# Feed-forward phase: DMA semaphores for the activation loads, residual loads and output stores, and the turnover between the two sequence halves

A Trainium2 kernel in raw Bass, reviewed for correctness before it was run.

## The reference

~~~python
import numpy as np
import jax
import jax.numpy as jnp
def _softmax(x, axis=-1):
    return jax.nn.softmax(x, axis=axis)
def _gelu(x):
    return jax.nn.gelu(x, approximate=True)
def _silu(x):
    return jax.nn.silu(x)
def _sigmoid(x):
    return jax.nn.sigmoid(x)
def _layernorm(x, axis=-1, eps=1e-05):
    m = jnp.mean(x, axis=axis, keepdims=True)
    v = jnp.var(x, axis=axis, keepdims=True)
    return (x - m) / jnp.sqrt(v + eps)
def _scatter_add(tgt, idx, src, axis=0):
    return tgt.at[idx].add(src)
def _segment_sum(src, seg, n):
    return jax.ops.segment_sum(src, seg, n)
kernel_name = 'mk_decoder_preln_d1_seqx_r2_5d5f21'
def setup_inputs(seed: int=0):
    np.random.seed(seed)
    _w = jnp.asarray
    def _rec_inputs():
        import jax
        import jax.numpy as jnp
        _rk = jax.random.key(seed)
        x = -0.0003929 + 0.9999 * jax.random.normal(jax.random.fold_in(_rk, 1), (2, 1024, 512), jnp.float32)
        _lenS = 1024 - jax.random.randint(jax.random.fold_in(_rk, 7), (2,), 0, max(1, 1024 // 4) + 1, jnp.int32)
        _lenS2 = 2048 - jax.random.randint(jax.random.fold_in(_rk, 8), (2,), 0, max(1, 2048 // 4) + 1, jnp.int32)
        _ctx_1024P = jax.random.normal(jax.random.fold_in(_rk, 11), (2, 16, 512), jnp.float32)
        _ctx_1024c = jax.random.dirichlet(jax.random.fold_in(_rk, 511), 0.3 * jnp.ones((16,), jnp.float32), (2, 2048))
        _ctx_1024t = jnp.einsum('bsk,bkd->bsd', _ctx_1024c, _ctx_1024P)
        _ctx_1024t = _ctx_1024t * jax.lax.rsqrt(jnp.mean(jnp.square(_ctx_1024t)) + 1e-12) * 0.953939
        ctx_1024 = 2.81802e-05 + 1.00001 * (_ctx_1024t + 0.3 * jax.random.normal(jax.random.fold_in(_rk, 611), (2, 2048, 512), jnp.float32))
        return (x, ctx_1024)
    x, ctx_1024 = _rec_inputs()
    def _L0_attn_setup():
        import jax, jax.numpy as jnp
        import numpy as np
        D_MODEL = 512
        N_HEADS = 16
        D_HEAD = D_MODEL // N_HEADS
        K_WIN = 8
        DILATION = 2
        EPS = 1e-06
        def _dilated_mask(N):
            i = jnp.arange(N)[:, None]
            j = jnp.arange(N)[None, :]
            diff = j - i
            return (jnp.abs(diff) <= K_WIN * DILATION) & (jnp.mod(diff, DILATION) == 0)
        key = jax.random.key(seed)
        ks = jax.random.split(key, 5)
        B, N = (2, 1024)
        s_in = 1.0 / np.sqrt(D_MODEL)
        x = jax.random.normal(ks[0], (B, N, D_MODEL), dtype=jnp.float32)
        qkv_w = jax.random.uniform(ks[1], (3 * D_MODEL, D_MODEL), dtype=jnp.float32, minval=-s_in, maxval=s_in)
        qkv_b = jax.random.uniform(ks[2], (3 * D_MODEL,), dtype=jnp.float32, minval=-s_in, maxval=s_in)
        out_w = jax.random.uniform(ks[3], (D_MODEL, D_MODEL), dtype=jnp.float32, minval=-s_in, maxval=s_in)
        out_b = jax.random.uniform(ks[4], (D_MODEL,), dtype=jnp.float32, minval=-s_in, maxval=s_in)
        return {'x': x, 'qkv_w': qkv_w, 'qkv_b': qkv_b, 'out_w': out_w, 'out_b': out_b}
    _L0_attn_all = _L0_attn_setup()
    _L0_attn_in = {k: v for k, v in _L0_attn_all.items() if k in ('qkv_w', 'qkv_b', 'out_w', 'out_b')}
    del _L0_attn_all
    def _L0_xattn_setup():
        import jax, jax.numpy as jnp
        import numpy as np
        B, L, D = (8, 1024, 512)
        key = jax.random.key(seed)
        ks = jax.random.split(key, 9)
        scale = 1.0 / np.sqrt(D)
        return {'query_source': jax.random.normal(ks[0], (B, L, D), dtype=jnp.float32), 'key_source': jax.random.normal(ks[1], (B, L, D), dtype=jnp.float32), 'value_source': jax.random.normal(ks[2], (B, L, D), dtype=jnp.float32), 'Wq': jax.random.normal(ks[3], (D, D), dtype=jnp.float32) * scale, 'bq': jnp.zeros((D,), dtype=jnp.float32), 'Wk': jax.random.normal(ks[4], (D, D), dtype=jnp.float32) * scale, 'bk': jnp.zeros((D,), dtype=jnp.float32), 'Wv': jax.random.normal(ks[5], (D, D), dtype=jnp.float32) * scale, 'bv': jnp.zeros((D,), dtype=jnp.float32)}
    _L0_xattn_all = _L0_xattn_setup()
    _L0_xattn_in = {k: v for k, v in _L0_xattn_all.items() if k in ('Wq', 'bq', 'Wk', 'bk', 'Wv', 'bv')}
    del _L0_xattn_all
    def _L0_ffn_setup():
        import jax, jax.numpy as jnp
        import numpy as np
        DIM = 512
        HIDDEN = 1536
        SCALE = 1.0 / 127.0
        def _dequant(w_int, dtype):
            return w_int.astype(dtype) * jnp.asarray(SCALE, dtype)
        key = jax.random.key(seed)
        k_x, k_g, k_u, k_d = jax.random.split(key, 4)
        x = jax.random.normal(k_x, (4, 1024, DIM), dtype=jnp.float32)
        w_gate = jax.random.randint(k_g, (HIDDEN, DIM), -127, 128, dtype=jnp.int32)
        w_up = jax.random.randint(k_u, (HIDDEN, DIM), -127, 128, dtype=jnp.int32)
        w_down = jax.random.randint(k_d, (DIM, HIDDEN), -127, 128, dtype=jnp.int32)
        return {'x': x, 'w_gate': w_gate, 'w_up': w_up, 'w_down': w_down}
    _L0_ffn_all = _L0_ffn_setup()
    _L0_ffn_in = {k: v for k, v in _L0_ffn_all.items() if k in ('w_gate', 'w_up', 'w_down')}
    del _L0_ffn_all
    return {'x': x, 'ctx_1024': ctx_1024, 'L0_attn_qkv_w': _L0_attn_in['qkv_w'], 'L0_attn_qkv_b': _L0_attn_in['qkv_b'], 'L0_attn_out_w': _L0_attn_in['out_w'], 'L0_attn_out_b': _L0_attn_in['out_b'], 'L0_xattn_Wq': _L0_xattn_in['Wq'], 'L0_xattn_bq': _L0_xattn_in['bq'], 'L0_xattn_Wk': _L0_xattn_in['Wk'], 'L0_xattn_bk': _L0_xattn_in['bk'], 'L0_xattn_Wv': _L0_xattn_in['Wv'], 'L0_xattn_bv': _L0_xattn_in['bv'], 'L0_ffn_w_gate': _L0_ffn_in['w_gate'], 'L0_ffn_w_up': _L0_ffn_in['w_up'], 'L0_ffn_w_down': _L0_ffn_in['w_down']}
def reference(x, ctx_1024, L0_attn_qkv_w, L0_attn_qkv_b, L0_attn_out_w, L0_attn_out_b, L0_xattn_Wq, L0_xattn_bq, L0_xattn_Wk, L0_xattn_bk, L0_xattn_Wv, L0_xattn_bv, L0_ffn_w_gate, L0_ffn_w_up, L0_ffn_w_down):
    import jax
    import jax.numpy as jnp
    def _L0_attn_ref(x, qkv_w, qkv_b, out_w, out_b):
        import jax, jax.numpy as jnp
        import numpy as np
        D_MODEL = 512
        N_HEADS = 16
        D_HEAD = D_MODEL // N_HEADS
        K_WIN = 8
        DILATION = 2
        EPS = 1e-06
        def _dilated_mask(N):
            i = jnp.arange(N)[:, None]
            j = jnp.arange(N)[None, :]
            diff = j - i
            return (jnp.abs(diff) <= K_WIN * DILATION) & (jnp.mod(diff, DILATION) == 0)
        B, N, D = x.shape
        qkv = x @ qkv_w.T + qkv_b
        q, k, v = jnp.split(qkv, 3, axis=-1)
        def heads(t):
            return t.reshape(B, N, N_HEADS, D_HEAD).transpose(0, 2, 1, 3)
        q, k, v = (heads(q), heads(k), heads(v))
        q = q / (jnp.linalg.norm(q, axis=-1, keepdims=True) + EPS)
        k = k / (jnp.linalg.norm(k, axis=-1, keepdims=True) + EPS)
        scale = jnp.float32(1.0)
        allowed = _dilated_mask(N)
        scores = jnp.einsum('bhnd,bhmd->bhnm', q, k) * scale
        scores = jnp.where(allowed[None, None], scores, -jnp.inf)
        attn = jax.nn.softmax(scores, axis=-1)
        out = jnp.einsum('bhnm,bhmd->bhnd', attn, v)
        out = out.transpose(0, 2, 1, 3).reshape(B, N, D)
        return out @ out_w.T + out_b
    def _L0_xattn_ref(query_source, key_source, value_source, Wq, bq, Wk, bk, Wv, bv):
        import jax, jax.numpy as jnp
        import numpy as np
        B, L, D = (8, 1024, 512)
        q = query_source @ Wq + bq
        k = key_source @ Wk + bk
        v = value_source @ Wv + bv
        scores = jnp.einsum('bqd,bkd->bqk', q, k)
        attn = jax.nn.softmax(scores, axis=-1)
        out = jnp.einsum('bqk,bkd->bqd', attn, v)
        return out
    def _L0_ffn_ref(x, w_gate, w_up, w_down):
        import jax, jax.numpy as jnp
        import numpy as np
        DIM = 512
        HIDDEN = 1536
        SCALE = 1.0 / 127.0
        def _dequant(w_int, dtype):
            return w_int.astype(dtype) * jnp.asarray(SCALE, dtype)
        wg = _dequant(w_gate, x.dtype)
        wu = _dequant(w_up, x.dtype)
        wd = _dequant(w_down, x.dtype)
        gate = jnp.einsum('bsd,hd->bsh', x, wg)
        up = jnp.einsum('bsd,hd->bsh', x, wu)
        h = jax.nn.silu(gate) * up
        return jnp.einsum('bsh,dh->bsd', h, wd)
    x = x + _L0_attn_ref(_layernorm(x, axis=-1), L0_attn_qkv_w, L0_attn_qkv_b, L0_attn_out_w, L0_attn_out_b)
    x = x + _L0_xattn_ref(_layernorm(x, axis=-1), ctx_1024, ctx_1024, L0_xattn_Wq, L0_xattn_bq, L0_xattn_Wk, L0_xattn_bk, L0_xattn_Wv, L0_xattn_bv)
    x = x + _L0_ffn_ref(_layernorm(x, axis=-1), L0_ffn_w_gate, L0_ffn_w_up, L0_ffn_w_down)
    return x
_drawn_inputs = setup_inputs
def setup_inputs(seed=0):
    import zlib
    import numpy as np
    out = dict(_drawn_inputs(seed))
    spreads = {'L0_xattn_bq': (0.0, 0.1), 'L0_xattn_bk': (0.0, 0.1), 'L0_xattn_bv': (0.0, 0.1)}
    factors = {}
    for name, (base, spread) in spreads.items():
        noise = np.random.default_rng([zlib.crc32(name.encode()), seed]).standard_normal(out[name].shape)
        drawn = base * np.exp(spread * noise) if base else spread * noise
        out[name] = jnp.asarray(drawn.astype(out[name].dtype))
    for name, factor in factors.items():
        out[name] = (out[name] * factor).astype(out[name].dtype)
    return out
~~~

## The kernel before

This version failed with a semaphore race:

~~~text
SemaphoreRace: DVE (I-4771) waits for semaphore $110 fxn_landed >= 16, which can be met by SP (I-470) (incremented it to 16) and also by SP (I-471) (incremented it to 32): on hardware the wait may pass after either.
~~~

Parts that the change does not touch are left out, as marked.

~~~python
from contextlib import ExitStack
import concourse.bass as bass
from concourse import mybir
F32 = mybir.dt.float32
F32R = mybir.dt.float32r
I32 = mybir.dt.int32
ALU = mybir.AluOpType
ACT = mybir.ActivationFunctionType
AX = mybir.AxisListType
P = 128
NB = 2
T = 2048
D = 512
DK = D // P
SEQ = 512
ST = SEQ // P
NT = T // P
HG = 4
HPG = 4
DH = 32
H = HG * HPG
HALO = 8
WIN = P + 2 * HALO
CTX = 2048
CK = CTX // P
BT = T // NB // P
FH = 1536
FK = FH // P
NPROD = 7
NIT = FK
TH = T // NB // P
LN_EPS = 1e-5
NORM_EPS = 1e-6
WSCALE = 1.0 / 127.0
NS = 2 * NB
UN = HG * ST
LATE = (7, 15)
NCHAIN = 11
NR = 4
NSTAGE = 4
NEARLY = 11
FIRST = 11
# ... lines 43 to 47 left out
def ring_uses():
# ... lines 49 to 53 left out
    for s in range(NS):
        more = s + 1 < NS
        for n in range(UN):
# ... lines 57 to 65 left out
            if n < 4:
                yield ("qk", s, 1, t)
            elif n < 8:
                yield from (("v", s, 1, m) for m in value_parts(s, n))
                if more:
                    yield ("x", s + 1, t)
                if s:
                    yield ("o", s - 1, t)
            elif n < 12:
                yield from (("v", s, 1, m) for m in value_parts(s, n))
                if more:
# ... lines 77 to 136 left out
def decoder_layer(nc, x, ctx_n, ctx_t, wqkv_t, qkv_b, wo_t, out_b, wq_t, bq, wk_t, bk, wv, bv,
                  wg_t, wu_t, wd_t, out):
    x1_dram = nc.dram_tensor("x1_scratch", [T, D], F32, kind="Internal").ap()
    x2_dram = nc.dram_tensor("x2_scratch", [T, D], F32, kind="Internal").ap()
    qp_dram = nc.dram_tensor("qp_scratch", [NT, P, D], F32, kind="Internal").ap()
    with ExitStack() as ctx:
        def sb(scope, name, shape, dt=F32):
            return scope.enter_context(nc.sbuf_tensor(name, shape, dt))
        def sem(name):
            return ctx.enter_context(nc.semaphore(name))
        score = ctx.enter_context(nc.psum_tensor("score", [P, 4, 512], F32))
        work = ctx.enter_context(nc.psum_tensor("work", [P, 4, 512], F32))
# ... lines 149 to 162 left out
def attention_phase(nc, ctx, plan, sem, score, ident, mhalf, wait_pad, q_const, work, ring, links,
                    x, wqkv_t, qkv_b, wo_t, out_b, wq_t, bq, wk_t, bk, x1_dram, qp_dram, cross):
    sb = plan.put
    PC = 2 * 2 * P
    PV = 2 * P
    PW = PC + PV
# ... lines 169 to 199 left out
    ob_row = sb("ob_row", [P, D])
    xn = sb("xn", [P, 2, D])
    over_xs = Plan(nc, plan.at)
    xs = sb("xs", [P, ST, D])
    bqp = sb("bqp", [P, DK])
    bqbk = sb("bqbk", [P, 1])
# ... lines 206 to 208 left out
    NH = 2 * ST * 2 * HPG
    NU = 2 * 2 * HPG
# ... lines 211 to 221 left out
    xin_landed = [sem(f"xin_landed{i}") for i in range(3)]
    x_v = x.rearrange("(s t p) d -> s p t d", t=ST, p=P)
    raw = over.put("w_raw", [P, 2, DK, PW])
    raw_o = over_xs.put("wo_raw", [P, DK, D])
# ... lines 226 to 247 left out
    CONSTS = 8 + HPG
# ... lines 249 to 259 left out
    KEYS, WQ, WK, SECOND, VALUES, WO = DK, DK + 1, DK + 2, DK + 3, 2 * DK + 3, 2 * DK + 4
# ... lines 261 to 271 left out
    def xn_of(key):
        return xn[:, nth_norm[key] % 2, :]
    def group(s, g):
        return s * HG + g
    def pieces(k):
        half = SEQ // 2
        return (slice(0, half), slice(half, SEQ)) if k == NS * HG - 1 else (slice(0, SEQ),)
    xs_landed = sem("xs_landed")
    st1_done, ag1_done, ve1_done, pw1_done, rstd1_done = (sem(f"{n}1_done") for n in ("st", "ag", "ve", "pw", "rstd"))
    st2_done, ag2_done, ve2_done, pw2_done, rstd2_done = (sem(f"{n}2_done") for n in ("st", "ag", "ve", "pw", "rstd"))
# ... lines 282 to 309 left out
    with nc.Block() as block:
        @block.sync
        def _(sp):
            def next_tile(k):
                sp.wait_ge(xn_done, nth_norm[(1, (k - 3) // ST, (k - 3) % ST)] + 1)
                sp.wait_ge(xin_landed[k % 3], 16 * (k // 3))
                sp.dma_start(x_in[:, k % 3, :], x_v[k // ST][:, k % ST, :]).then_inc(xin_landed[k % 3], 16)
            def store(s):
                wait_freed(sp, ("o", s, ST - 1))
                sp.dma_start(x1_v[s], xs[:]).then_inc(x1_stored, 16)
            def store_q(s):
                wait_freed(sp, ("z", s, DK - 1))
                sp.dma_start(qp_v[s], xs[:]).then_inc(qp_stored, 16)
            for t in range(3):
                sp.dma_start(x_in[:, t, :], x_v[0][:, t, :]).then_inc(xin_landed[t], 16)
            for k in range(DK):
                sp.dma_start(raw[:, 0, k, :], wqkv_v[:, 0, k, :]).then_inc(wqkv_landed[0][k], 16)
# ... lines 327 to 344 left out
            for s in range(NS):
                for k in range(ST * (s + 1) + 3, min(ST * (s + 2) + 3, ST * NS)):
                    next_tile(k)
                if not s:
                    sp.wait_ge(set_lo, WO + 1)
                    sp.dma_start(xs[:], x_v[0]).then_inc(xs_landed, 16)
                if s:
                    store(s - 1)
# ... lines 353 to 363 left out
                if s:
                    store_q(s - 1)
                    sp.wait_ge(qp_stored, 16 * s)
                    sp.wait_ge(xs_landed, 16 * s)
                    sp.dma_start(xs[:], x_v[s]).then_inc(xs_landed, 16)
            cross.load_q(sp, 2)
            for n in range(8, 12):
# ... lines 371 to 379 left out
        def _(pool):
            PL = nc.gpsimd
# ... lines 382 to 438 left out
            def out_bias(s, t):
                pool.wait_ge(xs_landed, 16 * s + 16)
                PL.tensor_tensor(xs[:, t, :], xs[:, t, :], ob_row[:], ALU.add).then_inc(xb_done, 1)
            constants(pool)
            for t in range(ST):
# ... lines 444 to 484 left out
        def _(act):
            A = nc.scalar
# ... lines 487 to 500 left out
            def norm2(s, t):
                key = (2, s, t)
                act.wait_ge(rstd2_done, s * ST + t + 1)
                free_buffer(key)
                A.activation(xn_of(key), xs[:, t, :], ACT.Identity, bias=nb2[:, t:t + 1],
                             scale=rstd2[:, t:t + 1]).then_inc(xn_done, 1)
            def free_buffer(key):
# ... lines 508 to 553 left out
            def query(s, m):
                key = ("z", s, m)
                wait_filled(act, key)
                if m == 0:
                    act.wait_ge(x1_stored, 16 * s + 16)
                A.activation(xs[:, :, P * m:P * m + P], bank(key).rearrange("p (t c) -> p t c", t=ST),
                             ACT.Identity, bias=bqp[:, m:m + 1]).then_inc(act_freed, 1)
            norm1(0, 0)
# ... lines 562 to 593 left out
            for s in range(NS):
                more = s + 1 < NS
                for n in range(UN):
# ... lines 597 to 605 left out
                    if n < 4:
                        squares(s, 1, t)
                        if n == 2 and s:
                            out_hi(group(s, -1))
                    elif n < 8:
                        for m in value_parts(s, n):
                            v_tile(s, 1, m)
                        if more:
                            turned("x", s + 1, t, xt_h, x_hi)
                    elif n < 12:
                        for m in value_parts(s, n):
                            v_tile(s, 1, m)
# ... lines 618 to 681 left out
        def _(dve):
            V = nc.vector
# ... lines 684 to 695 left out
            def spread2(s, t):
# ... lines 697 to 699 left out
                V.memset(wait_pad[:, 2:3], 0.0)
                V.bn_stats(stats2[:, t, :], xs[:, t, :]).then_inc(st2_done, 1)
                dve.wait_ge(st2_done, k + 1)
                V.memset(wait_pad[:, 3:4], 0.0)
# ... lines 704 to 772 left out
            def residual(s, t):
                key = ("o", s, t)
                wait_filled(dve, key)
                dve.wait_ge(xb_done, s * ST + t + 1)
                V.tensor_tensor(xs[:, t, :], bank(key), xs[:, t, :], ALU.add).then_inc(dve_freed, 1)
                wait_freed(dve, key)
            def constant(s, t):
# ... lines 780 to 824 left out
            for s in range(NS):
                more = s + 1 < NS
                for n in range(UN):
# ... lines 828 to 845 left out
                    if n < 4:
                        qk_tile(s, 1, t)
                    elif n < 8:
                        if more:
                            turned("x", s + 1, t, xt_h, xt_l, x_hi)
                        if s:
                            residual(s - 1, t)
                    elif n < 12 and more:
                        qk_tile(s + 1, 0, t)
                    if n in (1, 2, 3, 5) and more:
# ... lines 856 to 932 left out
        def _(pe):
            PE = nc.tensor
# ... lines 935 to 1065 left out
            for s in range(NS):
                more = s + 1 < NS
                for n in range(UN):
# ... lines 1069 to 1079 left out
                    if n < 4:
                        project_qk(s, 1, t)
                    elif n < 8:
                        for m in value_parts(s, n):
                            project_v(s, 1, m)
                        if more:
                            transposes("x", s + 1, t)
                        if s:
                            project_out(s - 1, t)
                    elif n < 12:
                        for m in value_parts(s, n):
                            project_v(s, 1, m)
# ... lines 1092 to 1142 left out
def cross_programs(nc, plan, sem, score, work, ident, q_const, small, ring, links,
# ... lines 1144 to 1164 left out
    SB = CTX // 512
    NP = CK // 2
    NW = DK // 2
    AHEAD = NP // 2
# ... lines 1169 to 1171 left out
    FFN_TURNS = (3, 5, 7, 9, 11, 13)
# ... lines 1173 to 1367 left out
    V = nc.vector
# ... lines 1369 to 1451 left out
    PE = nc.tensor
# ... lines 1453 to 1469 left out
    def pe_pt(pe, g, c):
# ... lines 1471 to 1473 left out
        else:
            if c >= 2:
                pe.wait_ge(ptl_done, g * 4 + c - 1)
            elif isinstance(g, int) and g == 1:
                pe.wait_ge(ptl_done, 4)
            else:
# ... lines 1480 to 1541 left out
            tiles(pe, b, body)
        def last_turn():
            turn(NB * BT - 1)
        def last_project():
            project(NB * BT - 1)
            pe.wait_ge(x2_done, NB * BT)
        ffn.pe_rest(pe, last_turn, last_project)
    return CrossPrograms({
        "load_piece": load_piece, "load_q": load_q, "sync": sync_program, "pool": pool_program,
        "act_split": act_split, "act_query": lambda act, g: act_query(act, g, g % 2),
        "act_exps": lambda act, g: act_exps(act, g, g), "act_pt": lambda act, c: act_pt(act, 0, c), "act": act_program,
        "dve_split": dve_split, "dve_query": lambda dve, g: dve_query(dve, g, g % 2),
        "dve_maxima": dve_maxima, "dve_shifts": lambda dve, g: dve_shifts(dve, g, g),
        "dve_total": lambda dve, g: dve_total(dve, g, g), "dve_pt": lambda dve, c: dve_pt(dve, 0, c),
        "dve": dve_program, "pe_scores": lambda pe, g, c: pe_scores(pe, 0, g, g, c, not g),
        "pe_pt": lambda pe, c: pe_pt(pe, 0, c), "pe": pe_program})
class FfnPrograms:
    def __init__(self, **programs):
        self.sync_x, self.sync_lead, self.sync_rest, self.pool_x, self.pool_lead, self.pool_rest = (
            programs[n] for n in ("sync_x", "sync_lead", "sync_rest", "pool_x", "pool_lead", "pool_rest"))
        self.act_lead, self.act_rest, self.dve_x, self.dve_lead, self.dve_rest = (
            programs[n] for n in ("act_lead", "act_rest", "dve_x", "dve_lead", "dve_rest"))
        self.pe_turn, self.pe_rest = programs["pe_turn"], programs["pe_rest"]
def ffn_events():
    for j in range(NPROD - 1):
        yield from (("x", 0, j, 0), ("x", 0, j, 1))
    for it in range(NIT):
        def turned(*js):
            for j in js:
                if it == NIT // 2 - 1:
                    yield from (("x", 1, j, 0), ("x", 1, j, 1))
        def down(n):
            if it:
                yield ("d", it - 1, n)
        yield from (("p", it, 0, 0), ("p", it, 0, 1))
        if it % (NIT // 2) == 0:
            yield from (("x", it // (NIT // 2), NPROD - 1, 0), ("x", it // (NIT // 2), NPROD - 1, 1))
        yield from (("p", it, 0, 2), ("p", it, 0, 3))
        for n in range(3):
            yield from down(n)
            yield ("p", it, 0, 4 + n)
        yield from down(3)
        for n in range(3):
            yield ("p", it, 1, n)
            yield from down(4 + n)
        yield ("p", it, 1, 3)
        yield from turned(0)
        yield from down(7)
        yield from turned(1)
        yield ("p", it, 1, 4)
        yield from turned(2)
        yield ("p", it, 1, 5)
        yield from turned(3, 4)
        yield ("p", it, 1, 6)
        yield from turned(5)
    for n in range(TH):
        yield ("d", NIT - 1, n)
def ffn_programs(nc, plan, sem, score, work, ident, mhalf, wait_pad, wg_t, wu_t, wd_t, x2_dram, out):
    sb = plan.put
    HK = D // 2
    tn = sb("tn", [P, 3, ST, HK])
    w = sb("w_hl", [P, 3, NPROD, 2, 2 * P], F32R)
    wsum = sb("wsum", [P, 4, 2 * P])
    wd_raw = sb("wd_raw", [P, 2, D], I32)
    m1 = sb("m1", [P, SEQ])
    stage = sb("w_stage", [P, 2, DK, 2 * P])
    plan.skip(2048)
    xn = sb("fxn", [P, TH, D])
    u = sb("fu", [P, 4, SEQ])
    g = sb("fg", [P, 4, SEQ])
    wd = sb("wd_hl", [P, 2, 2, D], F32R)
    xt = sb("fxt", [P, NPROD, 2, 2, SEQ], F32R)
    hid = sb("hid", [P, 4, 2, SEQ], F32R)
    xs = sb("fx", [P, TH, D])
    plan.skip(4096)
    stats = sb("fstats", [P, TH, 6])
    mv = sb("fmv", [P, TH, 2])
    ve = sb("fve", [P, TH])
    rstd = sb("frstd", [P, TH])
    U2, U3, U4, C22 = (u[:, i, :] for i in range(4))
    HB = NIT // 2
    xn_landed = sem("fxn_landed")
    xs_landed = sem("fxs_landed")
    w_staged = [sem("wg_staged"), sem("wu_staged")]
    wd_landed = sem("wd_landed")
    st_done = sem("fst_done")
    ag_done = sem("fag_done")
    ve_done = sem("fve_done")
    rstd_done = sem("frstd_done")
    xn_done = sem("fxn_done")
    tn_done = sem("ftn_done")
    pe_done = sem("ffn_pe_done")
    xt_hi = sem("fxt_hi_done")
    xt_lo = sem("fxt_lo_done")
    w_float = sem("w_float")
    wsum_done = sem("wsum_done")
    w_hi = sem("fw_hi")
    w_lo = sem("fw_lo")
    wd_hi = sem("fwd_hi")
    wd_lo = sem("fwd_lo")
    m1_done = sem("m1_done")
    sums_done = sem("fsums_done")
    silu_done = sem("silu_done")
    hid_done = sem("hid_done")
    hidh_done = sem("hidh_done")
    hidl_done = sem("hidl_done")
    acc_done = sem("facc_done")
    stored = sem("fstored")
    x_v = x2_dram.rearrange("(s t p) d -> s p t d", t=TH, p=P)
    o_v = out.rearrange("(s t p) d -> s p t d", t=TH, p=P)
    w_v = [a.rearrange("(k p) n -> p k n", p=P) for a in (wg_t, wu_t)]
    wd_v = wd_t.rearrange("(f p) n -> p f n", p=P)
    events = list(ffn_events())
    nth_event = {key: n for n, key in enumerate(events)}
    uses = [key for key in events if key[0] == "x" or (key[0] == "p" and key[3] != 2)]
    nth_use = {key: n for n, key in enumerate(uses)}
    banks = [score[:, i, :] for i in range(4)] + [work[:, i, :] for i in range(2)]
    W_AT = (0, 2, 1, 3, 4, 5, 6)
    W_PIECE = (1, 2, 1, 2, 2, 2, 3)
    def bank(key):
        if key[0] == "p" and key[3] == 2:
            key = key[:3] + (0,)
        return banks[nth_use[key] % len(banks)]
    def wait_pe(eng, *key):
        eng.wait_ge(pe_done, nth_event[key] + 1)
    def sums_count(it, m, n):
        return 12 * it + 6 * m + n
    def wait_bank(eng, key):
        n = nth_use[key] - len(banks)
        if n < 0:
            return
        kind, a, b, c = uses[n]
        if kind == "x":
            eng.wait_ge(xt_lo, 2 * NPROD * a + 2 * b + c + 1)
        elif c:
            eng.wait_ge(sums_done, sums_count(a, b, {1: 1, 3: 2, 4: 4, 5: 5, 6: 6}[c]))
        elif b:
            eng.wait_ge(hid_done, 4 * a + 1)
        else:
            eng.wait_ge(silu_done, 4 * a + 1)
    def raw_parts(m):
        return stage[:, m, :, 0:P].rearrange("p (a k) c -> p a k c", a=2), stage[:, m, 2:4, P:2 * P]
    def w_parts(n, part):
        slot = w[:, n % 3, :, part, :]
        return slot[:, 0:2].rearrange("p a (k c) -> p a k c", c=P), slot[:, 2:6], \
            slot[:, 6].rearrange("p (k c) -> p k c", c=P)
    def down_order(it):
        return (4, 5, 6, 7, 0, 1, 2, 3) if it == NIT - 1 else tuple(range(TH))
    def load_w(sp, n):
        if n >= 2:
            sp.wait_ge(w_lo, 3 * (n - 1))
        it, m = n // 2, n % 2
        f = 2 * P * (it % HB)
        sp.dma_start(stage[:, m].bitcast(I32), w_v[m][:, :, f:f + 2 * P]).then_inc(w_staged[m], 16)
    def load_wd(sp, it):
        if it:
            sp.wait_ge(wd_lo, it)
        f = 2 * (it % HB)
        sp.dma_start(wd_raw[:], wd_v[:, f:f + 2, :]).then_inc(wd_landed, 16)
    def sync_x(sp, s=0):
        for h in range(2):
            sp.dma_start(xn[:, ST * h:ST * h + ST, :], x_v[s][:, ST * h:ST * h + ST, :]).then_inc(xn_landed, 16)
    def sync_lead(sp):
        load_w(sp, 0)
        load_w(sp, 1)
        load_wd(sp, 0)
    def sync_rest(sp):
        for h in range(2):
            sp.dma_start(xs[:, ST * h:ST * h + ST, :], x_v[0][:, ST * h:ST * h + ST, :]).then_inc(xs_landed, 16)
        load_w(sp, 2)
        load_w(sp, 3)
        for it in range(1, NIT):
            if it + 1 < NIT:
                load_w(sp, 2 * it + 2)
            load_wd(sp, it)
            if it + 1 < NIT:
                load_w(sp, 2 * it + 3)
            if it == 1:
                wait_pe(sp, "x", 0, NPROD - 1, 1)
                sp.wait_ge(xn_landed, 32)
                sync_x(sp, 1)
            if it == HB:
                for t in range(TH):
                    sp.wait_ge(acc_done, TH * (it - 1) + t + 1)
                    sp.dma_start(o_v[0][:, t], xs[:, t]).then_inc(stored, 16)
                    if t >= 2:
                        sp.wait_ge(stored, 16 * (t - 1))
                        sp.dma_start(xs[:, t - 2], x_v[1][:, t - 2]).then_inc(xs_landed, 16)
                for t in range(TH - 2, TH):
                    sp.wait_ge(stored, 16 * (t + 1))
                    sp.dma_start(xs[:, t], x_v[1][:, t]).then_inc(xs_landed, 16)
        for n, t in enumerate(down_order(NIT - 1)):
            sp.wait_ge(acc_done, TH * (NIT - 1) + n + 1)
            sp.dma_start(o_v[1][:, t], xs[:, t]).then_inc(stored, 16)
        sp.wait_ge(stored, 2 * TH * 16)
    PL = nc.gpsimd
    def pool_roots(pool, s):
        pool.wait_ge(ve_done, s + 1)
        for h in range(2):
            PL.tensor_tensor(rstd[:, ST * h:ST * h + ST], ve[:, ST * h:ST * h + ST], mhalf[:, 0:ST], ALU.pow)\
                .then_inc(rstd_done, 1)
    def pool_tokens(pool, s):
        half1, half2 = xn[:, 0:ST], xn[:, ST:TH]
        pool.wait_ge(xn_done, TH * s + TH)
        if s:
            wait_pe(pool, "x", s - 1, NPROD - 1, 1)
        PL.tensor_tensor(tn[:, 0], half2[:, :, 0:HK], half1[:, :, 0:HK], ALU.subtract).then_inc(tn_done, 1)
        pool.wait_ge(tn_done, 4 * s + 1)
        PL.tensor_tensor(tn[:, 1], half2[:, :, HK:D], tn[:, 0], ALU.subtract).then_inc(tn_done, 1)
        PL.tensor_tensor(half2[:, :, 0:HK], half2[:, :, HK:D], half2[:, :, 0:HK], ALU.subtract).then_inc(tn_done, 1)
        pool.wait_ge(tn_done, 4 * s + 2)
        PL.tensor_tensor(tn[:, 2], tn[:, 1], half1[:, :, HK:D], ALU.subtract).then_inc(tn_done, 1)
    def pool_weights(pool, n):
        m = n % 2
        pool.wait_ge(w_float, n + 1)
        if n:
            pool.wait_ge(w_lo, 3 * n - 1)
        def blk(a, k):
            return stage[:, m, 2 * k:2 * k + 2, P * a:P * a + P]
        def place(i):
            return wsum[:, i].rearrange("p (k c) -> p k c", c=P)
        PL.tensor_tensor(place(2), blk(1, 0), blk(1, 1), ALU.add).then_inc(wsum_done, 1)
        PL.tensor_tensor(place(1), blk(0, 0), blk(1, 0), ALU.subtract).then_inc(wsum_done, 1)
        pool.wait_ge(wsum_done, 4 * n + 1)
        PL.tensor_tensor(place(0), place(2), blk(0, 0), ALU.subtract).then_inc(wsum_done, 1)
        pool.wait_ge(wsum_done, 4 * n + 3)
        PL.tensor_tensor(place(3), blk(0, 1), place(0), ALU.subtract).then_inc(wsum_done, 1)
    def pool_hidden(pool, it, q):
        pool.wait_ge(hidh_done, 4 * it + q + 1)
        PL.tensor_tensor(hid[:, q, 1, :], g[:, q, :], hid[:, q, 0, :].bitcast(F32), ALU.subtract).then_inc(hidl_done, 1)
    def pool_lead(pool):
        pool_tokens(pool, 0)
        pool_weights(pool, 0)
        pool_weights(pool, 1)
    def pool_rest(pool):
        for it in range(NIT):
            if it + 1 < NIT:
                pool_weights(pool, 2 * it + 2)
            if it == HB - 3:
                pool_roots(pool, 1)
            if it == HB - 2:
                pool_tokens(pool, 1)
            pool_hidden(pool, it, 0)
            if it + 1 < NIT:
                pool_weights(pool, 2 * it + 3)
            for q in range(1, 4):
                pool_hidden(pool, it, q)
    A = nc.scalar
    def act_weights(act, n, piece):
        it, m = n // 2, n % 2
        if piece == 0:
            act.wait_ge(w_staged[m], 16 * it + 16)
            A.copy(stage[:, m], stage[:, m].bitcast(I32)).then_inc(w_float, 1)
            act.wait_ge(w_float, n + 1)
            if n >= 3:
                wait_pe(act, "p", (n - 3) // 2, (n - 3) % 2, 6)
            A.copy(w_parts(n, 0)[0], raw_parts(m)[0]).then_inc(w_hi, 1)
        elif piece == 1:
            act.wait_ge(wsum_done, 4 * n + 4)
            A.copy(w_parts(n, 0)[1], wsum[:]).then_inc(w_hi, 1)
        else:
            A.copy(w_parts(n, 0)[2], raw_parts(m)[1]).then_inc(w_hi, 1)
    def act_turned(act, s, j):
        for k in range(2):
            wait_pe(act, "x", s, j, k)
            A.copy(xt[:, j, 0, k, :], bank(("x", s, j, k))).then_inc(xt_hi, 1)
    def act_first(act, it, m):
        wait_pe(act, "p", it, m, 0)
        if it or m:
            act.wait_ge(sums_done, sums_count(it, m, 0) - 5)
        A.copy(m1[:], bank(("p", it, m, 0))).then_inc(m1_done, 1)
    def act_silu(act, it, q):
        src = (bank(("p", it, 0, 2)), C22, U4, U3)[q]
        if q == 0:
            wait_pe(act, "p", it, 0, 2)
        else:
            act.wait_ge(sums_done, sums_count(it, 0, (0, 4, 5, 6)[q]))
        if it:
            act.wait_ge(hidl_done, 4 * (it - 1) + q + 1)
        A.activation(g[:, q, :], src, ACT.Silu, scale=WSCALE).then_inc(silu_done, 1)
    def act_hidden(act, it, q):
        act.wait_ge(hid_done, 4 * it + q + 1)
        if it:
            wait_pe(act, "d", it - 1, 3 if q in (0, 3) else TH - 1)
        A.copy(hid[:, q, 0, :], g[:, q, :]).then_inc(hidh_done, 1)
    def act_down(act, it):
        act.wait_ge(wd_landed, 16 * it + 16)
        if it:
            wait_pe(act, "d", it - 1, TH - 1)
        A.copy(wd[:, :, 0, :], wd_raw[:]).then_inc(wd_hi, 1)
    def act_lead(act):
        act_weights(act, 0, 0)
        act_weights(act, 0, 1)
        act_weights(act, 0, 2)
        for j in range(NPROD - 1):
            act_turned(act, 0, j)
            if 1 <= j < 4:
                act_weights(act, 1, j - 1)
    def act_rest(act, last_finish):
        for it in range(NIT):
            more = it + 1 < NIT
            before = it == HB - 1
            act_first(act, it, 0)
            if it == 0:
                last_finish()
            if it % HB == 0:
                act_turned(act, it // HB, NPROD - 1)
            if more:
                act_weights(act, 2 * it + 2, 0)
            act_silu(act, it, 0)
            if more:
                act_weights(act, 2 * it + 2, 1)
                act_weights(act, 2 * it + 2, 2)
            act_silu(act, it, 1)
            act_silu(act, it, 2)
            act_silu(act, it, 3)
            act_first(act, it, 1)
            if more:
                act_weights(act, 2 * it + 3, 0)
                act_weights(act, 2 * it + 3, 1)
                act_weights(act, 2 * it + 3, 2)
            act_hidden(act, it, 0)
            if before:
                act_turned(act, 1, 0)
            act_down(act, it)
            if before:
                act_turned(act, 1, 1)
                act_turned(act, 1, 2)
            act_hidden(act, it, 1)
            if before:
                act_turned(act, 1, 3)
            act_hidden(act, it, 2)
            if before:
                act_turned(act, 1, 4)
            act_hidden(act, it, 3)
            if before:
                act_turned(act, 1, 5)
    V = nc.vector
    def dve_stats(dve, s):
        for h in range(2):
            dve.wait_ge(xn_landed, 32 * s + 16 * h + 16)
            V.memset(wait_pad[:, 1:2], 0.0)
            for t in range(ST * h, ST * h + ST):
                V.bn_stats(stats[:, t, :], xn[:, t, :]).then_inc(st_done, 1)
        dve.wait_ge(st_done, TH * s + TH)
        V.memset(wait_pad[:, 0:1], 0.0)
        for t in range(TH):
            V.bn_aggr(mv[:, t, :], stats[:, t, :]).then_inc(ag_done, 1)
        dve.wait_ge(ag_done, TH * s + TH)
        V.tensor_scalar(ve[:], mv[:, :, 1], LN_EPS, None, ALU.add).then_inc(ve_done, 1)
    def dve_norm(dve, s, t):
        dve.wait_ge(rstd_done, 2 * s + 2)
        V.tensor_scalar(xn[:, t, :], xn[:, t, :], mv[:, t, 0:1], rstd[:, t:t + 1], ALU.subtract, ALU.mult)\
            .then_inc(xn_done, 1)
    def dve_weights(dve, n, piece):
        hi, lo = w_parts(n, 0)[piece], w_parts(n, 1)[piece]
        dve.wait_ge(w_hi, 3 * n + piece + 1)
        src = wsum[:] if piece == 1 else raw_parts(n % 2)[piece // 2]
        V.tensor_tensor(lo, src, hi.bitcast(F32), ALU.subtract).then_inc(w_lo, 1)
    def dve_turned(dve, s, j):
        for k in range(2):
            dve.wait_ge(xt_hi, 2 * NPROD * s + 2 * j + k + 1)
            V.tensor_tensor(xt[:, j, 1, k, :], bank(("x", s, j, k)), xt[:, j, 0, k, :].bitcast(F32), ALU.subtract)\
                .then_inc(xt_lo, 1)
    def dve_u2(dve, it, m):
        wait_pe(dve, "p", it, m, 1)
        dve.wait_ge(m1_done, 2 * it + m + 1)
        V.tensor_tensor(U2, bank(("p", it, m, 1)), m1[:], ALU.add).then_inc(sums_done, 1)
    def dve_u3(dve, it, m):
        wait_pe(dve, "p", it, m, 3)
        dve.wait_ge(sums_done, sums_count(it, m, 1))
        if m:
            dve.wait_ge(silu_done, 4 * it + 4)
        V.tensor_tensor(U3, bank(("p", it, m, 3)), U2, ALU.add).then_inc(sums_done, 1)
    def dve_u4(dve, it, m):
        wait_pe(dve, "p", it, m, 4)
        V.tensor_tensor(U4, bank(("p", it, m, 4)), U2, ALU.add).then_inc(sums_done, 1)
        dve.wait_ge(sums_done, sums_count(it, m, 2))
        V.tensor_tensor(C22, bank(("p", it, m, 4)), U3, ALU.add).then_inc(sums_done, 1)
    def dve_c12(dve, it, m):
        wait_pe(dve, "p", it, m, 5)
        dve.wait_ge(sums_done, sums_count(it, m, 3))
        V.tensor_tensor(U4, bank(("p", it, m, 5)), U4, ALU.add).then_inc(sums_done, 1)
    def dve_c21(dve, it, m):
        wait_pe(dve, "p", it, m, 6)
        V.tensor_tensor(U3, U3, bank(("p", it, m, 6)), ALU.subtract).then_inc(sums_done, 1)
    def dve_hidden(dve, it, q):
        src = (bank(("p", it, 1, 2)), C22, U4, U3)[q]
        if q == 0:
            wait_pe(dve, "p", it, 1, 2)
            dve.wait_ge(silu_done, 4 * it + 1)
        else:
            dve.wait_ge(sums_done, sums_count(it, 1, (0, 4, 5, 6)[q]))
        V.scalar_tensor_tensor(g[:, q, :], src, WSCALE, g[:, q, :], ALU.mult, ALU.mult).then_inc(hid_done, 1)
    def dve_down(dve, it):
        dve.wait_ge(wd_hi, it + 1)
        V.tensor_tensor(wd[:, :, 1, :], wd_raw[:], wd[:, :, 0, :].bitcast(F32), ALU.subtract).then_inc(wd_lo, 1)
    def dve_add(dve, it, n):
        if it < 0:
            return
        t = down_order(it)[n]
        wait_pe(dve, "d", it, n)
        if it == 0:
            dve.wait_ge(xs_landed, 32)
        elif it == HB:
            dve.wait_ge(xs_landed, 32 + 16 * t + 16)
        else:
            dve.wait_ge(acc_done, TH * (it - 1) + t + 1)
        V.scalar_tensor_tensor(xs[:, t, :], work[:, 2 + n % 2, :], WSCALE, xs[:, t, :], ALU.mult, ALU.add)\
            .then_inc(acc_done, 1)
    def dve_x(dve):
        dve_stats(dve, 0)
        for t in range(TH):
            dve_norm(dve, 0, t)
    def dve_lead(dve):
        for piece in range(3):
            dve_weights(dve, 0, piece)
        for j in range(NPROD - 1):
            dve_turned(dve, 0, j)
            if 1 <= j < 4:
                dve_weights(dve, 1, j - 1)
    def dve_rest(dve, last_finish, last_result):
        for it in range(NIT):
            more = it + 1 < NIT
            before = it == HB - 1
            if it == 0:
                last_finish()
            dve_u2(dve, it, 0)
            if it % HB == 0:
                dve_turned(dve, it // HB, NPROD - 1)
            if it == 0:
                last_result()
            dve_u3(dve, it, 0)
            if more:
                dve_weights(dve, 2 * it + 2, 0)
            dve_add(dve, it - 1, 0)
            dve_u4(dve, it, 0)
            dve_add(dve, it - 1, 1)
            if more:
                dve_weights(dve, 2 * it + 2, 1)
            dve_c12(dve, it, 0)
            dve_add(dve, it - 1, 2)
            if more:
                dve_weights(dve, 2 * it + 2, 2)
            dve_c21(dve, it, 0)
            dve_add(dve, it - 1, 3)
            if it == HB - 4:
                dve_stats(dve, 1)
            if it == HB - 3:
                for t in range(TH):
                    dve_norm(dve, 1, t)
            dve_add(dve, it - 1, 4)
            dve_u2(dve, it, 1)
            dve_add(dve, it - 1, 5)
            dve_hidden(dve, it, 0)
            dve_add(dve, it - 1, 6)
            dve_u3(dve, it, 1)
            if before:
                dve_turned(dve, 1, 0)
            dve_add(dve, it - 1, 7)
            if more:
                dve_weights(dve, 2 * it + 3, 0)
            if before:
                dve_turned(dve, 1, 1)
            dve_u4(dve, it, 1)
            if before:
                dve_turned(dve, 1, 2)
            dve_hidden(dve, it, 1)
            dve_c12(dve, it, 1)
            if before:
                dve_turned(dve, 1, 3)
            dve_hidden(dve, it, 2)
            if before:
                dve_turned(dve, 1, 4)
            dve_c21(dve, it, 1)
            dve_hidden(dve, it, 3)
            if before:
                dve_turned(dve, 1, 5)
            dve_down(dve, it)
            if more:
                dve_weights(dve, 2 * it + 3, 1)
                dve_weights(dve, 2 * it + 3, 2)
        for n in range(TH):
            dve_add(dve, NIT - 1, n)
    PE = nc.tensor
    done = []
    def end(key, last):
# ... lines 2029 to 2031 left out
    def pe_turn(pe, s, j):
        src = (xn[:, 0:ST, 0:HK], tn[:, 1], xn[:, 0:ST, HK:D], xn[:, ST:TH, 0:HK], tn[:, 0], xn[:, ST:TH, HK:D],
               tn[:, 2])[j]
        for k in range(2):
# ... lines 2036 to 2044 left out
    def product(pe, it, m, j):
        n, key = 2 * it + m, ("p", it, m, j)
        if m == 0 and it % HB == 0:
            pe.wait_ge(xt_lo, 2 * NPROD * (it // HB) + 2 * j + 2)
        pe.wait_ge(w_lo, 3 * n + W_PIECE[j])
        if j == 2:
# ... lines 2051 to 2059 left out
    def down(pe, it, n):
# ... lines 2061 to 2066 left out
        if TH * it + n >= 2:
            pe.wait_ge(acc_done, TH * it + n - 1)
        tiles = (0, 3) if t < ST else (2, 1)
        for f, q in enumerate(tiles):
# ... lines 2071 to 2073 left out
    def pe_rest(pe, last_turn, last_project):
        for it in range(NIT):
            before = it == HB - 1
            product(pe, it, 0, 0)
            if it == 0:
                last_turn()
            product(pe, it, 0, 1)
            if it % HB == 0:
                pe_turn(pe, it // HB, NPROD - 1)
            product(pe, it, 0, 2)
            if it == 0:
# ... lines 2085 to 2121 left out
_OUT_SHAPE = (2, 1024, 512)
def kernel(**inputs):
# ... lines 2124 to 2154 left out
    for name, a in laid.items():
        a = np.ascontiguousarray(a)
        arrays[f"in_{name}"] = a
        args.append(nc.dram_tensor(f"in_{name}", a.shape, mybir.dt.from_np(a.dtype), kind="ExternalInput").ap())
    args.append(nc.dram_tensor("out_y", (2048, 512), F32, kind="ExternalOutput").ap())
# ... lines 2160 to 2164 left out
~~~

## The change

The feed-forward phase loads two four-tile halves of activations and of residuals, and the change gives each half its own landing semaphore. A wait then names exactly one transfer. Output stores are counted per half as well. At the turnover between the first and second 1024 rows, the per-tile store and reload pipeline becomes four stores, one wait for all four, and one reload per half. The waits in `dve_stats`, `dve_add` and the sync program are renumbered to match.

~~~diff
--- before.py
+++ after.py
@@ -1619,10 +1619,10 @@
     ve = sb("fve", [P, TH])
     rstd = sb("frstd", [P, TH])
     U2, U3, U4, C22 = (u[:, i, :] for i in range(4))
     HB = NIT // 2
-    xn_landed = sem("fxn_landed")
-    xs_landed = sem("fxs_landed")
+    xn_landed = [sem(f"fxn_landed{h}") for h in range(2)]
+    xs_landed = [sem(f"fxs_landed{h}") for h in range(2)]
     w_staged = [sem("wg_staged"), sem("wu_staged")]
     wd_landed = sem("wd_landed")
     st_done = sem("fst_done")
     ag_done = sem("fag_done")
@@ -1645,9 +1645,9 @@
     hid_done = sem("hid_done")
     hidh_done = sem("hidh_done")
     hidl_done = sem("hidl_done")
     acc_done = sem("facc_done")
-    stored = sem("fstored")
+    stored = [sem(f"fstored{h}") for h in range(2)]
     x_v = x2_dram.rearrange("(s t p) d -> s p t d", t=TH, p=P)
     o_v = out.rearrange("(s t p) d -> s p t d", t=TH, p=P)
     w_v = [a.rearrange("(k p) n -> p k n", p=P) for a in (wg_t, wu_t)]
     wd_v = wd_t.rearrange("(f p) n -> p f n", p=P)
@@ -1699,16 +1699,18 @@
         f = 2 * (it % HB)
         sp.dma_start(wd_raw[:], wd_v[:, f:f + 2, :]).then_inc(wd_landed, 16)
     def sync_x(sp, s=0):
         for h in range(2):
-            sp.dma_start(xn[:, ST * h:ST * h + ST, :], x_v[s][:, ST * h:ST * h + ST, :]).then_inc(xn_landed, 16)
+            sp.dma_start(xn[:, ST * h:ST * h + ST, :], x_v[s][:, ST * h:ST * h + ST, :]).then_inc(xn_landed[h], 16)
     def sync_lead(sp):
         load_w(sp, 0)
         load_w(sp, 1)
         load_wd(sp, 0)
+    def load_xs(sp, s, h):
+        sp.dma_start(xs[:, ST * h:ST * h + ST, :], x_v[s][:, ST * h:ST * h + ST, :]).then_inc(xs_landed[h], 16)
     def sync_rest(sp):
-        for h in range(2):
-            sp.dma_start(xs[:, ST * h:ST * h + ST, :], x_v[0][:, ST * h:ST * h + ST, :]).then_inc(xs_landed, 16)
+        load_xs(sp, 0, 0)
+        load_xs(sp, 0, 1)
         load_w(sp, 2)
         load_w(sp, 3)
         for it in range(1, NIT):
             if it + 1 < NIT:
@@ -1717,24 +1719,24 @@
             if it + 1 < NIT:
                 load_w(sp, 2 * it + 3)
             if it == 1:
                 wait_pe(sp, "x", 0, NPROD - 1, 1)
-                sp.wait_ge(xn_landed, 32)
+                for h in range(2):
+                    sp.wait_ge(xn_landed[h], 16)
                 sync_x(sp, 1)
             if it == HB:
-                for t in range(TH):
-                    sp.wait_ge(acc_done, TH * (it - 1) + t + 1)
-                    sp.dma_start(o_v[0][:, t], xs[:, t]).then_inc(stored, 16)
-                    if t >= 2:
-                        sp.wait_ge(stored, 16 * (t - 1))
-                        sp.dma_start(xs[:, t - 2], x_v[1][:, t - 2]).then_inc(xs_landed, 16)
-                for t in range(TH - 2, TH):
-                    sp.wait_ge(stored, 16 * (t + 1))
-                    sp.dma_start(xs[:, t], x_v[1][:, t]).then_inc(xs_landed, 16)
+                for h in range(2):
+                    for t in range(ST * h, ST * h + ST):
+                        sp.wait_ge(acc_done, TH * (it - 1) + t + 1)
+                        sp.dma_start(o_v[0][:, t], xs[:, t]).then_inc(stored[h], 16)
+                    sp.wait_ge(xs_landed[h], 16)
+                    sp.wait_ge(stored[h], 16 * ST)
+                    load_xs(sp, 1, h)
         for n, t in enumerate(down_order(NIT - 1)):
             sp.wait_ge(acc_done, TH * (NIT - 1) + n + 1)
-            sp.dma_start(o_v[1][:, t], xs[:, t]).then_inc(stored, 16)
-        sp.wait_ge(stored, 2 * TH * 16)
+            sp.dma_start(o_v[1][:, t], xs[:, t]).then_inc(stored[t // ST], 16)
+        for h in range(2):
+            sp.wait_ge(stored[h], 2 * ST * 16)
     PL = nc.gpsimd
     def pool_roots(pool, s):
         pool.wait_ge(ve_done, s + 1)
         for h in range(2):
@@ -1878,9 +1880,9 @@
                 act_turned(act, 1, 5)
     V = nc.vector
     def dve_stats(dve, s):
         for h in range(2):
-            dve.wait_ge(xn_landed, 32 * s + 16 * h + 16)
+            dve.wait_ge(xn_landed[h], 16 * s + 16)
             V.memset(wait_pad[:, 1:2], 0.0)
             for t in range(ST * h, ST * h + ST):
                 V.bn_stats(stats[:, t, :], xn[:, t, :]).then_inc(st_done, 1)
         dve.wait_ge(st_done, TH * s + TH)
@@ -1940,12 +1942,10 @@
         if it < 0:
             return
         t = down_order(it)[n]
         wait_pe(dve, "d", it, n)
-        if it == 0:
-            dve.wait_ge(xs_landed, 32)
-        elif it == HB:
-            dve.wait_ge(xs_landed, 32 + 16 * t + 16)
+        if it % HB == 0:
+            dve.wait_ge(xs_landed[t // ST], 16 * (it // HB) + 16)
         else:
             dve.wait_ge(acc_done, TH * (it - 1) + t + 1)
         V.scalar_tensor_tensor(xs[:, t, :], work[:, 2 + n % 2, :], WSCALE, xs[:, t, :], ALU.mult, ALU.add)\
             .then_inc(acc_done, 1)
~~~

## The check

The check is the build for the chip, then a run in the instruction-level simulator with its race detector on. The run must end, and the outputs must be finite and agree with the reference within bounds. The ways it can end:

A. it passes
B. a data race: two accesses to the same memory (SBUF, PSUM or DRAM) that nothing orders, a PSUM bank conflict among them
C. a semaphore race: a wait that different increments can meet, or an increment or clear that is not ordered with a wait and can change what the wait sees
D. deadlock or hang: instructions wait on each other for ever, whether the build finds the cycle, the simulator stops, or the run times out
E. NaN or inf turns up in an output or on the way
F. wrong values: finite, but they differ from the reference by more than the check allows
G. a read of memory that was never written or still holds another tile's data, or an access out of bounds
H. the build refuses the kernel: no space, an operand or instruction that the hardware rules do not allow, or a check of the builder such as low-precision accumulation
I. the chip stops the program with an error

## The review, before the run

Constants: `NIT` = 12, `HB` = 6, `TH` = 8, `ST` = 4.

**The reported wait.** `sync_x` puts two DMAs in flight. With one shared semaphore, 16 could come from either DMA or from a mix of their engines. The Trainium skill's DMA page says this of two transfers sharing a semaphore. Now half h increments only `xn_landed[h]`, and `dve_stats` waits for `16 * s + 16`.
- The second increment of each semaphore follows `wait_pe(sp, "x", 0, NPROD - 1, 1)` and `sp.wait_ge(xn_landed[h], 16)`.
- That PE event comes after the normalisation and the token sums, so the DVE's wait for 16 precedes any move towards 32.
- The same chain covers overwriting `xn`. Safe.

**`xs_landed[h]`.** `load_xs(sp, 0, h)` brings it to 16 and `load_xs(sp, 1, h)` to 32.
- `dve_add` waits for 16 at it = 0 and 32 at it = 6, from `16 * (it // HB) + 16`.
- `down_order` is the identity at both trips, so `t // ST` picks the half that holds the tile.
- The reload follows `acc_done` values 41 to 44 for half 0 and 45 to 48 for half 1, which are `dve_add(5, t)`. The it = 0 waits are therefore long past, and `sp.wait_ge(xs_landed[h], 16)` states it again.

**`stored[h]`.** Four stores bring it from 0 to 64, and SP waits for `16 * ST` = 64, so all four are needed in any order.
- The last trip adds four more per half. Its order (4..7, 0..3) maps correctly through `t // ST`.
- The final wait is `2 * ST * 16` = 128 on each semaphore. No partial count is waited on any more.

**Reuse of `xs`.** DVE writes, `acc_done`, store, `stored[h]` = 64, reload, `xs_landed[h]` = 32, `dve_add(6, t)`. Each link is a visible wait. The reload slice matches the four tiles just stored.

**Deadlock at the turnover.** SP now holds until half 0 is stored, then half 1.
- It needs `dve_add(5, 0..7)`, which run in DVE trip 6. That trip handles weights 14 and 15 and `dve_down(6)`. SP issues `load_w(14)`, `load_wd(6)` and `load_w(15)` before the block.
- Those loads need `w_lo` 39 and 42 and `wd_lo` 6, all reached in DVE trip 5.
- `load_w(16)` comes after the block, and weights 16 are first used in trip 7.
- `dve_add(6, 0)` is also in trip 7, so no `dve_add(5, ·)` waits on the reload. No cycle.

**Other DMA counters in this phase.**
- `w_staged[m]`: `load_w(n)` waits for `w_lo >= 3 * (n - 1)`, so weights n-2 have passed ACT and DVE. One transfer per semaphore is in flight.
- `wd_landed`: the next load waits for `wd_lo >= it`, which follows ACT's landing wait. Safe.
- Neither has SP wait directly on its own landing semaphore; the ordering is transitive.

**Engine counters.** `w_lo`, `w_hi`, `sums_done`, `acc_done`, `silu_done`, `hid_done`, `wsum_done` and `tn_done` each have one producing engine. Spot checks: `sums_count` steps 1 to 6 match U2, U3, U4, C22, C12, C21. `wsum` reuse waits for `3 * n - 1`, the end of piece 1 of weights n-1.

**Build and numerics.** Three more semaphores: the failing one was $110, and the skill's overview gives 256 per core. The list names are used consistently in all visible code. `load_xs` is defined before use. Arithmetic, shapes and dtypes are untouched.

**Least trust.** The earlier run stopped at an early FFN wait, so its report says nothing definite about later FFN accesses or the tail of the cross phase. The hidden x2 store counters and the overlay of FFN buffers on cross buffers are not visible here. A second semaphore complaint there, or a detector that rejects four unordered increments even for a wait on their total, is the main remaining risk. `stored[h] >= 64` should be legitimate, because no subset of the four reaches 64.

Chances: A 0.67, B 0.08, C 0.15, D 0.03, E 0.01, F 0.03, G 0.01, H 0.01, I 0.01.

Forecast: A.

## The result

The version failed with a data race.

~~~text
RaceCondition: Single-core race (core 0)
WRITE(wait_pad) without proper synchronization with prior op WRITE(wait_pad) which is DVE instruction #789, but this WRITE is only synchronized with DVE instructions through #787.
Prior Instruction I-4763 : DVE Memset wait:S[fxn_landed0]>=16 out=[dt.float32@wait_pad_set+1:[[10, 128], [1, 1]]] mode=Const constant=0 
Current Instruction I-4769 : DVE Memset wait:S[fxn_landed1]>=16 out=[dt.float32@wait_pad_set+1:[[10, 128], [1, 1]]] mode=Const constant=0 
~~~

## The repair

A later version passed the same check. Against the failing version:

~~~diff
--- before.py
+++ after.py
@@ -1777,22 +1777,21 @@
         pool_weights(pool, 1)
     def pool_rest(pool):
         for it in range(NIT):
             if it + 1 < NIT:
                 pool_weights(pool, 2 * it + 2)
             if it == HB - 3:
                 pool_roots(pool, 1)
             if it == HB - 2:
                 pool_tokens(pool, 1)
-            pool_hidden(pool, it, 0)
             if it + 1 < NIT:
                 pool_weights(pool, 2 * it + 3)
-            for q in range(1, 4):
+            for q in range(4):
                 pool_hidden(pool, it, q)
     A = nc.scalar
     def act_weights(act, n, piece):
         it, m = n // 2, n % 2
         if piece == 0:
             act.wait_ge(w_staged[m], 16 * it + 16)
             A.copy(stage[:, m], stage[:, m].bitcast(I32)).then_inc(w_float, 1)
             act.wait_ge(w_float, n + 1)
             if n >= 3:
@@ -1874,25 +1873,27 @@
                 act_turned(act, 1, 3)
             act_hidden(act, it, 2)
             if before:
                 act_turned(act, 1, 4)
             act_hidden(act, it, 3)
             if before:
                 act_turned(act, 1, 5)
     V = nc.vector
     def dve_stats(dve, s):
+        if s:
+            dve.wait_ge(xn_done, TH * s)
         for h in range(2):
             dve.wait_ge(xn_landed[h], 16 * s + 16)
-            V.memset(wait_pad[:, 1:2], 0.0)
+            V.memset(wait_pad[:, 4 + h:5 + h], 0.0)
             for t in range(ST * h, ST * h + ST):
                 V.bn_stats(stats[:, t, :], xn[:, t, :]).then_inc(st_done, 1)
         dve.wait_ge(st_done, TH * s + TH)
-        V.memset(wait_pad[:, 0:1], 0.0)
+        V.memset(wait_pad[:, 6:7], 0.0)
         for t in range(TH):
             V.bn_aggr(mv[:, t, :], stats[:, t, :]).then_inc(ag_done, 1)
         dve.wait_ge(ag_done, TH * s + TH)
         V.tensor_scalar(ve[:], mv[:, :, 1], LN_EPS, None, ALU.add).then_inc(ve_done, 1)
     def dve_norm(dve, s, t):
         dve.wait_ge(rstd_done, 2 * s + 2)
         V.tensor_scalar(xn[:, t, :], xn[:, t, :], mv[:, t, 0:1], rstd[:, t:t + 1], ALU.subtract, ALU.mult)\
             .then_inc(xn_done, 1)
     def dve_weights(dve, n, piece):
@@ -2048,20 +2049,23 @@
             pe.wait_ge(xt_lo, 2 * NPROD * (it // HB) + 2 * j + 2)
         pe.wait_ge(w_lo, 3 * n + W_PIECE[j])
         if j == 2:
             pe.wait_ge(m1_done, n + 1)
         else:
             wait_bank(pe, key)
         at = W_AT[j]
         for k in range(2):
             c = slice(P * k, P * k + P)
-            last = three(PE, bank(key), w[:, n % 3, at, 0, c], w[:, n % 3, at, 1, c], xt[:, j, 0, k, :], xt[:, j, 1, k, :],
-                         k == 0 and j != 2, k == 1)
+            w_h, w_l, x_h, x_l = w[:, n % 3, at, 0, c], w[:, n % 3, at, 1, c], xt[:, j, 0, k, :], xt[:, j, 1, k, :]
+            first = k == 0 and j != 2
+            PE.matmul(bank(key), w_h, x_h, start=first, stop=False, skip_group_check=True)
+            PE.matmul(bank(key), w_h, x_l, start=False, stop=False, skip_group_check=True)
+            last = PE.matmul(bank(key), w_l, x_h, start=False, stop=k == 1, skip_group_check=True)
         end(key, last)
     def down(pe, it, n):
         if it < 0:
             return
         t = down_order(it)[n]
         c = slice(P * (t % ST), P * (t % ST) + P)
         pe.wait_ge(wd_lo, it + 1)
         pe.wait_ge(hidl_done, 4 * it + (4 if t < ST else 3))
         if TH * it + n >= 2:
~~~

## Which parts matter

Each of these was run through the same check:

- only the part of the repair at lines 1786 to 1789 (from `pool_hidden(pool, it, 0)`) of the failing version: failed with a data race, as before
- only the part of the repair at lines 1889 to 1889 (from `V.memset(wait_pad[:, 0:1], 0.0)`) of the failing version: failed with a data race, as before
- only the part of the repair at lines 2057 to 2058 (from `last = three(PE, bank(key), w[:, n % 3, at, 0, c], w[:, n % 3, at, 1, `) of the failing version: failed with a data race, as before
- the repair without its part at lines 1786 to 1789 (from `pool_hidden(pool, it, 0)`) of the failing version: deadlocked ("DeadlockException: Deadlock detected! / simulate(): machine quiescent with 28 timeline(s) still parked — deadlock: /   core 0 I-10857: parked on DeviceAcquire { device: Engine { engine: PE, component: WAIT_STAGE }, role: OTHER, parts: DeviceParts { mask: 65535, mode: 0 } }")
- the repair without its part at lines 1883 to 1885 (from `for h in range(2):`) of the failing version: failed with a data race, as before
- the repair without its part at lines 1889 to 1889 (from `V.memset(wait_pad[:, 0:1], 0.0)`) of the failing version: passed the check

## Why

**The fault.** In `dve_stats` both trips of `for h in range(2):` execute `V.memset(wait_pad[:, 1:2], 0.0)`. The two memsets write the same column of the same scratch tensor. The tool names exactly these: I-4763 waits on `S[fxn_landed0]>=16`, I-4769 on `S[fxn_landed1]>=16`, and both have `out=[dt.float32@wait_pad_set+1...`.

Between them stand only four `V.bn_stats(...).then_inc(st_done, 1)` and a wait on a DMA semaphore. The memset carries no increment of its own. The four `bn_stats` increments are first waited for after the loop, at `dve.wait_ge(st_done, TH * s + TH)`. The wait on `fxn_landed1` orders the second memset after a DMA, not after the first trip's DVE work. The detector does not take program order on the DVE as an order between two writes. It finds the second memset synchronised only through DVE #787, while the first is #789.

`spread2` shows the safe form. There `dve.wait_ge(st2_done, k + 1)` waits on the engine's own counter before the call goes on, so the next call's memset of column 2 is ordered. The later `V.memset(wait_pad[:, 0:1], 0.0)` likewise follows the `st_done` wait.

The two memsets are unchanged context in the diff, so they were already there. The earlier run stopped at a wait for `fxn_landed >= 16`, the first trip's value, before the second memset could be judged.

**What removes it.** Lines 1883 to 1885 become `V.memset(wait_pad[:, 4 + h:5 + h], 0.0)`, with an added `dve.wait_ge(xn_done, TH * s)` for s = 1. The repair without this part failed with the same kind of race. Separate columns remove the overlap within one call, so this cures the reported conflict. No wait is added between the two memsets, and none is needed once they share no bytes. The added `xn_done` wait acts only at s = 1, whereas the memset waits in the message are for 16, the s = 0 value. It cannot have cured this pair. No run separates it from the column change.

**A second fault behind the first.** Without lines 1786 to 1789 the repair deadlocked. The code gives the cycle, already in trip `it` = 0.
- Pool order: `pool_weights(pool, 2)`, `pool_hidden(pool, 0, 0)`, `pool_weights(pool, 3)`.
- ACT order: `act_weights(act, 3, 0)`, `act_weights(act, 3, 1)`, `act_weights(act, 3, 2)`, `act_hidden(act, 0, 0)`.

Pool stops in `pool_hidden` for `hidh_done >= 1`, which `act_hidden(act, 0, 0)` would give. ACT stops earlier than that, in `act_weights(act, 3, 1)`, for `wsum_done >= 16`, which `pool_weights(pool, 3)` would give. Moving `pool_weights(pool, 2 * it + 3)` ahead of every `pool_hidden` of its trip breaks the cycle. The tool line names only a parked PE instruction, so the Pool and ACT cycle is read from the code. That part alone still failed with the race.

**Not involved.** Line 1889, column 0 to column 6, is unnecessary: the repair without it passed. The PE part at 2057 to 2058 alone left the race. Whether it is needed for a pass is not settled, because the repair without it was not run and `three` is left out. The columns alone, or the columns with the Pool reorder only, were also not run.

## On a chip

The reported overlap should do no harm on a chip: both memsets write 0.0 to the same column, so either order leaves the same bytes, and no visible line reads `wait_pad`. This rests on the code alone. The Pool and ACT cycle behind it is different: by the code's wait order it would hang a chip too, which was not run.

## The review in hindsight

The review checked `dve_stats` only for its semaphores. Under "The reported wait" it closed with "The same chain covers overwriting `xn`. Safe." and never listed `wait_pad` as a buffer that is written. It did not mention the memsets at all. The line `V.memset(wait_pad[:, 1:2], 0.0)` stood inside the diff's context, within a two-trip loop whose index does not appear in the column. Asking which wait on a DVE counter separates trip 0 from trip 1 would have found none before `dve.wait_ge(st_done, TH * s + TH)`.

The remark that the earlier run "says nothing definite about later FFN accesses" was right, but suspicion then went to parts not visible and to the four `stored` increments instead of the next trip of the same loop.

"No cycle." was argued only for SP and DVE at the turnover. "Engine counters" checked that each counter has one producing engine and spot-checked two counts, which says nothing of liveness. The printed `pool_rest` and `act_rest` show the `hidh_done` and `wsum_done` cycle in trip 0. B received 0.08 and D 0.03.

## What to carry to other kernels

Treat a dummy write that only carries a wait as a real write: two of them into the same bytes on an engine such as the DVE need a wait between them that covers that engine's own progress, or an explicit drain of that engine, or different bytes. A wait on a DMA semaphore does not order an instruction after earlier work of its own engine unless that DMA was itself issued after a wait on that work. When a check stopped early, reread everything after the stopping point as unchecked, beginning with the next trip of the same loop. For each pair of engines that wait on each other, lay both program orders side by side, since counting increments alone does not show a cycle.
